# A change to a kernel

A Trainium2 kernel in raw Bass. Each change is traced through the code before it is run; then its result is given, and at the end why.

## The inputs

From the reference program:

~~~python
kernel_name = 'mk_xattn_ffn_d1_seqx_r8_98c636'
~~~

The reference program's inputs, by name, type and shape:

~~~text
x: float32 [4, 256, 128]
ctx_2048: float32 [4, 512, 256]
L0_xattn_Wq: float32 [128, 1024]
L0_xattn_Wkv: float32 [256, 2048]
L0_xattn_null_kv: float32 [2, 64]
L0_xattn_Wout: float32 [1024, 128]
L0_xattn_ln_scale: float32 [128]
L0_xattn_ln_bias: float32 [128]
L0_ffn_ln1_w: float32 [128]
L0_ffn_ln2_w: float32 [128]
L0_ffn_wq: float32 [128, 128]
L0_ffn_wk: float32 [128, 64]
L0_ffn_wv: float32 [128, 64]
L0_ffn_wo: float32 [128, 128]
L0_ffn_router_w: float32 [128, 8]
L0_ffn_w_gate: float32 [8, 128, 448]
L0_ffn_w_up: float32 [8, 128, 448]
L0_ffn_w_down: float32 [8, 448, 128]
~~~

## The kernel

This version passes the check below. Parts that the changes do not touch are left out, as marked.

~~~python
from contextlib import ExitStack
import concourse.bass as bass
from concourse import mybir
F32 = mybir.dt.float32
F32R = mybir.dt.float32r
BF16 = mybir.dt.bfloat16
U32 = mybir.dt.uint32
ALU = mybir.AluOpType
ACT = mybir.ActivationFunctionType
AX_X = mybir.AxisListType.X
P = 128
BANK = 512
B, N, D = 4, 256, 128
TOK = B * N
TT = TOK // P
QT = N // P
M, C = 512, 256
KT = M // P
CT = C // P
H, DH = 16, 64
# ... lines 21 to 23 left out
FH, KV, HD = 16, 8, 8
REP = FH // KV
F_SCALE = float(HD) ** -0.5
E, HID = 8, 448
PAIRS = E // 2
SLABS = 2 * HID // P
CH = TOK // BANK
LN_EPS, RMS_EPS = 1e-5, 1e-6
MASKED = -1e30
def f(ap):
    return ap.bitcast(F32)
def in_tiles(dram):
    return dram.rearrange("b (t p) d -> p (b t) d", p=P)
# ... lines 37 to 40 left out
        last = dve.bn_stats(stats[:, t, :], src(t))
# ... lines 42 to 44 left out
        last = dve.bn_aggr(mean_var[:, t, :], stats[:, t, :])
# ... lines 46 to 73 left out
        last = act.activation(k.cT_hi[:, i, :], src[:, :], ACT.Copy)
    elif kind == "k":
        last = act.activation(k.keys_hi[:, i, :], src[:, :], ACT.Copy)
    else:
        last = act.activation(values_of(k, i, t, 0), by_head(src[:, :]), ACT.Copy)
# ... lines 79 to 83 left out
        last = dve.tensor_tensor(k.cT_lo[:, i, :], src[:, :], f(k.cT_hi[:, i, :]), ALU.subtract)
    elif kind == "k":
        last = dve.tensor_tensor(k.keys_lo[:, i, :], src[:, :], f(k.keys_hi[:, i, :]), ALU.subtract)
    else:
        last = dve.tensor_tensor(values_of(k, i, t, 1), by_head(src[:, :]), f(values_of(k, i, t, 0)), ALU.subtract)
    last.then_inc(k.first_lo, 1)
def load_and_split(nc, k, dram):
    with ExitStack() as ctx:
        def sb(name, shape, dt=F32):
            return ctx.enter_context(nc.sbuf_tensor(name, shape, dt))
        def sem(name):
            return ctx.enter_context(nc.semaphore(name))
# ... lines 96 to 108 left out
        pT = [ctx.enter_context(nc.psum_tensor(f"p_xnT{i}", [P, BANK], F32)) for i in range(2)]
# ... lines 110 to 120 left out
        block = ctx.enter_context(nc.Block())
# ... lines 122 to 125 left out
        def _(sp):
            sp.dma_start(k.x[:, :, :], in_tiles(dram["x"])).then_inc(x_in, 16)
            sp.dma_start(k.ident[:, :], dram["identity"]).then_inc(const_in, 16)
            sp.dma_start(k.ctx_raw[:, :, :], dram["ctx_2048"][0, :, :].rearrange("(t p) c -> p t c", p=P)).then_inc(k.ctx_in, 16)
            for cols, done in ((KEY_COLS, wk_in), (VALUE_COLS, wv_in)):
                sp.dma_start(wkv_raw[:, :, cols], dram["L0_xattn_Wkv"][:, cols].rearrange("(c p) n -> p c n", p=P)).then_inc(done, 16)
                if cols is KEY_COLS:
                    sp.dma_start(wq_raw[:, :, :], dram["L0_xattn_Wq"].rearrange("c (h d) -> c h d", h=H)).then_inc(wq_in, 16)
            sp.dma_start(wout_raw[:, :, :], dram["L0_xattn_Wout"].rearrange("(p r) d -> r p d", r=P)).then_inc(wout_in, 16)
# ... lines 135 to 164 left out
        def _(pool):
            pool.memset(k.one[:, :], 1.0)
            pool.memset(k.inv_root[:, :], -0.5)
            pool.memset(nv_diag[:, :, :], 0.0).then_inc(diag_zero, 1)
            pool.wait_ge(x_var, 2)
            pool.tensor_scalar(shifted[:, :], mean_var[:, :, 1], LN_EPS, 1.0, ALU.add, ALU.mult).then_inc(x_shifted, 1)
            pool.wait_ge(x_shifted, 1)
            pool.tensor_tensor(rstd[:, :], shifted[:, :], k.inv_root[:, :].broadcast_to([P, TT]), ALU.pow).then_inc(x_rstd, 1)
            pool.wait_ge(wq_hi_s, 1)
            pool.tensor_tensor(k.wq_lo[:, :, :], wq_raw[:, :, :], f(k.wq_hi[:, :, :]), ALU.subtract)
            pool.wait_ge(wout_hi_s, 1)
            pool.tensor_tensor(k.wout_lo[:, :, :], wout_raw[:, :, :], f(k.wout_hi[:, :, :]), ALU.subtract)
# ... lines 177 to 216 left out
        def _(pe):
            def unit(n):
                _, out = first(n)
# ... lines 220 to 266 left out
        last = pe.transpose(out[:, t * P:(t + 1) * P], k.yT[:, b % 2, t * P:(t + 1) * P], k.ident[:, :])
# ... lines 268 to 271 left out
        last = pe.transpose(out[:, t * P:(t + 1) * P], k.h_rms[:, t, :], k.ident[:, :])
    last.then_inc(k.hT_ps, 1)
def project_qkv(pe, k, b, out):
    pe.wait_ge(k.hT_lo_s, b + 1)
    for t in range(QT):
        cols = slice(t * P, (t + 1) * P)
# ... lines 278 to 303 left out
        last = dve.scalar_tensor_tensor(k.y_tok[:, t % QT, :], k.y_tok[:, t % QT, :], k.mv_y[:, t, 0:1], k.scale_row[:, :],
                                        ALU.subtract, ALU.mult)
# ... lines 306 to 309 left out
        last = dve.scalar_tensor_tensor(k.x1[:, t, :], k.y_tok[:, t % QT, :], k.rstd_y[:, t:t + 1], k.x1[:, t, :],
                                        ALU.mult, ALU.add)
# ... lines 312 to 320 left out
        last = dve.tensor_scalar(k.h_rms[:, t % QT, :], k.x1[:, t, :], k.mv_x[:, t, 0:1], k.to_h[:, t:t + 1], ALU.subtract, ALU.mult)
# ... lines 322 to 336 left out
        last = engine.tensor_tensor(out[:, :, :, a:a + HD // 2], src[:, :, :, c:c + HD // 2],
                                    sin[:, :, :, a:a + HD // 2].broadcast_to([P, QT, n, HD // 2]), ALU.mult)
# ... lines 339 to 368 left out
def cross_attention(nc, k, dram):
    with ExitStack() as ctx:
        def sb(name, shape, dt=F32):
            return ctx.enter_context(nc.sbuf_tensor(name, shape, dt))
        def sem(name):
            return ctx.enter_context(nc.semaphore(name))
        def bank(name):
            return ctx.enter_context(nc.psum_tensor(name, [P, BANK], F32))
# ... lines 377 to 383 left out
        probs = sb("attn_probs", [P, 2, 2, QT, M])
# ... lines 385 to 390 left out
        s_bank, t_bank, unit_bank, out_bank = banks[0:4], banks[4:6], banks[6], banks[7]
# ... lines 392 to 428 left out
        def rows(i):
# ... lines 430 to 434 left out
        block = ctx.enter_context(nc.Block())
        @block.sync
        def _(sp):
# ... lines 438 to 456 left out
        def _(pe):
# ... lines 458 to 615 left out
        def _(act):
# ... lines 617 to 643 left out
            def exponential(g, t, i):
# ... lines 645 to 651 left out
                act.activation(probs[:, g % 2, i, t, :], score_bank(G, i)[:, :], ACT.Exp, bias=bias[:, t, h:h + 1], scale=X_SCALE,
                               accum_out=row_sum[:, t, h:h + 1]).then_inc(p_exp, 1)
# ... lines 654 to 726 left out
        def _(dve):
# ... lines 728 to 830 left out
        def _(pool):
# ... lines 832 to 869 left out
            def o_split(g):
# ... lines 871 to 877 left out
                pool.tensor_tensor(o_lo[:, g % O_KEPT, :], o_sum[:, g % 2, :], f(o_hi[:, g % O_KEPT, :]), ALU.subtract).then_inc(o_lo_s, 1)
            def null_split(s):
# ... lines 880 to 886 left out
                pool.tensor_tensor(p0T_lo[:, :], p0T[:, :], f(p0T_hi[:, :]), ALU.subtract).then_inc(p0_lo_s, 1)
# ... lines 888 to 899 left out
            pool.tensor_tensor(k.x1[:, :, :], k.x1[:, :, :], over_tiles(k.bias_row), ALU.add).then_inc(k.x_bias_s, 1)
# ... lines 901 to 921 left out
def stage_helpers(nc, ctx):
    def sb(name, shape, dt=F32):
        return ctx.enter_context(nc.sbuf_tensor(name, shape, dt))
    def sem(name):
        return ctx.enter_context(nc.semaphore(name))
    def bank(name, shape=(P, BANK)):
        return ctx.enter_context(nc.psum_tensor(name, list(shape), F32))
    return sb, sem, bank
def self_attention(nc, k, dram):
    with ExitStack() as ctx:
        sb, sem, bank = stage_helpers(nc, ctx)
# ... lines 933 to 935 left out
        SA = B * KV
# ... lines 937 to 948 left out
        HELD = 4
# ... lines 950 to 956 left out
        mask_in, consts_s, zero_s = sem("mask_in"), sem("consts_s"), sem("zero_s")
        q_hi_s, q_quad_s, k_quad_s, f_ps, qT_s, kT_s, v_s = (
            sem(f"{n}4") for n in ("q_hi_s", "q_quad_s", "k_quad_s", "f_ps", "qT_s", "kT_s", "v_s"))
        s_ps, max_s, p_exp, a_ps, b_ps, a_hi_s, b_hi_s, a_lo_s, b_lo_s, o_ps, o_s, tok_ps, sum_s, ao_s = (
            sem(f"{n}4") for n in ("s_ps", "max_s", "p_exp", "a_ps", "b_ps", "a_hi_s", "b_hi_s", "a_lo_s", "b_lo_s", "o_ps", "o_s",
                                   "tok_ps", "sum_s", "ao_s"))
        block = ctx.enter_context(nc.Block())
# ... lines 964 to 989 left out
        def key_heads(b):
            return rotated_keys(k, b).rearrange("p t g d -> p (t g) d").unsqueeze(2).broadcast_to([P, QT * KV, REP, HD])
        def query_slot(b, a):
            return q_quad[:, b % 2, :, :, a, :].rearrange("p t h d -> p (t h) d")
        def query_heads(b):
            return rotated_queries(k, b).rearrange("p t h d -> p (t h) d")
        def lane(G):
            return oT[LANE * (G % HELD):LANE * (G % HELD) + VW, G // HELD % 2, :]
        @block.sync
# ... lines 999 to 1004 stand in the diff
                if b >= 2:
                    pool.wait_ge(f_ps, (b - 1) * 4)
                pool.wait_ge(k.k_done, b + 1)
                for a in (0, 1):
                    last = pool.tensor_scalar(key_slot(b, a), key_heads(b), 1.0, 1.0, ALU.mult, ALU.mult)
                linked(pool, k, last)
                for a in (2, 3):
                    last = pool.tensor_tensor(key_slot(b, a), key_heads(b), f(key_slot(b, 0)), ALU.subtract)
                last.then_inc(k_quad_s, 1)
            def values(first, last_batch):
# ... lines 1015 to 1018 left out
                head, tail = dst[:, :, :, 0:HD], dst[:, :, :, HD:2 * HD]
                linked(pool, k, pool.tensor_scalar(head, raw, 1.0, 1.0, ALU.mult, ALU.mult))
                pool.tensor_tensor(tail, raw, f(head), ALU.subtract).then_inc(v_s, 1)
            def attention_out(h):
                pool.wait_ge(sum_s, h + 1)
                heads = slice(h % 2 * FH // 2, (h % 2 + 1) * FH // 2)
                for t in range(QT):
                    m = slice(t * REP * HELD, (t + 1) * REP * HELD)
                    last = pool.tensor_tensor(k.ao[:, h // 2 * QT + t, heads, :].rearrange("p (q j) d -> p j q d", j=REP),
                                              ao_sum[:, h % 2, m, :].rearrange("p (j q) d -> p j q d", j=REP),
                                              rinv[:, h % 2, m].rearrange("p (j q) -> p j q", j=REP).unsqueeze(3)
                                              .broadcast_to([P, REP, HELD, HD]), ALU.mult)
                last.then_inc(ao_s, 1)
# ... lines 1032 to 1058 left out
            attention_out(0)
            rotate_keys(pool, k, LATE_BATCH)
            values(LATE_BATCH, B)
            query_quads(3)
            key_quads(3)
            attention_out(1)
            split_pair(pool, k, 0, 0)
# ... lines 1066 to 1072 stand in the diff
            def bank_read(turn):
                if turn < 2:
                    return
                kind, which = holders[turn - 2]
                if kind == "probs":
                    pe.wait_ge(a_lo_s, which + 1)
                elif kind == "tokens":
                    pe.wait_ge(sum_s, which + 1)
                elif kind == "features":
                    b, u = which
                    pe.wait_ge(qT_s if u < 2 else kT_s, 2 * b + u % 2 + 1)
                elif kind == "y":
                    pe.wait_ge(k.y_tok_s, which + 1)
                elif kind == "h":
                    pe.wait_ge(k.hT_s, which + 1)
                else:
                    pe.wait_ge(k.qkv_s, which + 1)
# ... lines 1090 to 1140 left out
            def tokens_first(h):
                out = free_bank("tokens", h)
                pe.wait_ge(zero_s, 1)
                pe.wait_ge(o_s, HELD * (h + 1))
                for t in range(QT):
                    for j in range(REP):
                        last = pe.transpose(out[:, (t * REP + j) * P:(t * REP + j + 1) * P],
                                            oT[:, h % 2, j * N + t * P:j * N + (t + 1) * P], k.ident[:, :])
                last.then_inc(tok_ps, 1)
# ... lines 1150 to 1184 left out
        def _(act):
# ... lines 1186 to 1201 left out
            def probs_head(G):
# ... lines 1203 to 1207 left out
                act.activation(pT_hi[:, G % 2, 0:KEYS0], a_of("probs", G)[:, :], ACT.Copy).then_inc(a_hi_s, 1)
                act.wait_ge(b_ps, G + 1)
                act.activation(pT_hi[:, G % 2, KEYS0:], b_bank[:, 0:KEYS1], ACT.Copy).then_inc(b_hi_s, 1)
            def output_copy(G):
# ... lines 1212 to 1215 left out
                if G // HELD >= 2:
                    act.wait_ge(tok_ps, G // HELD - 1)
                act.activation(lane(G), o_bank[0:VW, :], ACT.Copy).then_inc(o_s, 1)
# ... lines 1219 to 1230 left out
            for s in STEPS:
                probs_head(s)
                extra(s)
                if s == -3:
# ... lines 1235 to 1237 left out
                    act.activation(mask[:, :], mask_f[:, :], ACT.Copy).then_inc(consts_s, 1)
                    act.activation(ident_b[:, :], k.ident[:, :], ACT.Copy).then_inc(consts_s, 1)
# ... lines 1240 to 1242 left out
        def _(dve):
# ... lines 1244 to 1255 left out
            def probs_tail(G):
                if not 0 <= G < SA:
                    return
                dve.wait_ge(a_hi_s, G + 1)
                if G >= 2:
                    dve.wait_ge(o_ps, G - 1)
                dve.tensor_tensor(pT_lo[:, G % 2, 0:KEYS0], a_of("probs", G)[:, :], f(pT_hi[:, G % 2, 0:KEYS0]), ALU.subtract)\
                    .then_inc(a_lo_s, 1)
# ... lines 1264 to 1269 left out
            def output_copy(G):
# ... lines 1271 to 1274 left out
                if G // HELD >= 2:
                    dve.wait_ge(tok_ps, G // HELD - 1)
                dve.tensor_copy(lane(G), o_bank[0:VW, :]).then_inc(o_s, 1)
            def attention_sums(h):
# ... lines 1279 to 1283 left out
                dve.reciprocal(rinv[:, h % 2, :], out[:, :, 2 * HD]).then_inc(sum_s, 1)
# ... lines 1285 to 1297 left out
            for a in (1, 3):
                last = dve.scalar_tensor_tensor(query_slot(0, a), query_heads(0), F_SCALE, f(query_slot(0, 0)), ALU.mult, ALU.subtract)
            last.then_inc(q_quad_s, 1)
            for s in STEPS:
                if s == -3:
                    y_moments(dve, k, LATE_BATCH)
                    for u in range(2, 4):
                        keys_first(0, u, s_bank[u])
                maxima(s + 2)
                probs_tail(s)
# ... lines 1308 to 1382 stand in the diff
                t = slice(4 * i, 4 * i + 4)
                pool.wait_ge(sq_s, i + 1)
# ... lines 1385 to 1394 stand in the diff
            def link(ins):
                count[0] += 1
                ins.then_inc(step, 1)
# ... lines 1398 to 1621 stand in the diff
        def sb(name, shape, dt=F32):
            return ctx.enter_context(nc.sbuf_tensor(name, shape, dt))
        k.x, k.ident = sb("x", [P, TT, D]), sb("ident", [P, P])
        k.one, k.inv_root = sb("one", [P, 1]), sb("inv_root", [P, 1])
        k.yT = sb("yT", [P, 2, N])
        k.bias_row, k.scale_row, k.ln2_row = (sb(n, [P, D]) for n in ("bias_row", "scale_row", "ln2_row"))
        k.wqkv, k.ln1_col = sb("wqkv", [P, FH + 2 * KV, HD]), sb("ln1_col", [P, 1])
        k.cos, k.sin = sb("cos", [P, QT, HD]), sb("sin", [P, QT, HD])
        k.wo, k.router, k.iota = sb("wo", [P, D]), sb("router", [P, E]), sb("iota", [P, E])
        k.x1 = k.x
# ... lines 1632 to 1640 left out
        (k.y_whole, k.x_bias_s, k.y_tok_ps, k.y_tok_s, k.y_var, k.y_rstd, k.x1_s, k.x1_var, k.pool_step, k.dve_step,
         k.to_h_s, k.h_s, k.hT_ps, k.hT_s, k.hT_lo_s, k.qkv_ps, k.qkv_s, k.q_done, k.k_done) = (
            ctx.enter_context(nc.semaphore(n)) for n in (
                "y_whole", "x_bias_s", "y_tok_ps", "y_tok_s", "y_var", "y_rstd", "x1_s", "x1_var", "pool_step", "dve_step",
                "to_h_s", "h_s", "hT_ps", "hT_s", "hT_lo_s", "qkv_ps", "qkv_s", "q_done", "k_done"))
        with ExitStack() as own:
            def sw(name, shape, dt=F32R):
                return own.enter_context(nc.sbuf_tensor(name, shape, dt))
# ... lines 1649 to 1658 left out
            k.ctx_in, k.first_ps, k.first_hi, k.first_lo = (
                own.enter_context(nc.semaphore(n)) for n in ("ctx_in", "first_ps", "first_hi", "first_lo"))
            load_and_split(nc, k, dram)
            cross_attention(nc, k, dram)
        k.z = sb("z", [P, TT, D])
        k.ao = sb("ao", [P, TT, FH, HD])
        k.gu_raw, k.dn_raw = sb("gu_raw", [P, 2, 2, HID]), sb("dn_raw", [P, SLABS, D])
        k.gu_hi, k.gu_lo = (sb(f"gu_{s}", [P, 2, 2, 2 * HID], F32R) for s in ("hi", "lo"))
# ... lines 1667 to 1677 stand in the diff
    cos, sin = np.cos(angle), np.sin(angle)
    hidden = np.triu(np.full((P, P), MASKED, np.float32), 1)
    return {
        "identity": np.eye(P, dtype=np.float32),
        "rope_cos": np.concatenate([cos, cos], -1).astype(np.float32),
        "rope_sin": np.concatenate([-sin, sin], -1).astype(np.float32),
        "causal": np.concatenate([hidden] * QT, -1),
        "expert_ids": np.arange(E, dtype=np.float32),
    }
def kernel(**inputs):
# ... lines 1688 to 1692 left out
    dram = {name: nc.dram_tensor(f"in_{name}", a.shape, mybir.dt.from_np(a.dtype), kind="ExternalInput").ap()
# ... lines 1694 to 1698 left out
~~~

## The check

Each version is built for the chip and then run in the instruction-level simulator with its race detector on. The run must end, and the outputs must be finite and agree with the reference within bounds. A version can fail by a data race, a semaphore race, a deadlock, NaN or inf, wrong values, a read of memory that it has not written, or a refusal by the build. The simulator fills memory that was never written with NaN and refuses most reads of bytes that still belong to an earlier tile.

## Change 1, to the kernel above

~~~diff
--- before.py
+++ after.py
@@ -999,6 +999,8 @@
         def _(sp):
             sp.dma_start(mask_f[:, :], dram["causal"]).then_inc(mask_in, 16)
             fetch_pair(sp, k, dram, 0)
+            sp.wait_ge(k.split_s, 1)
+            fetch_pair(sp, k, dram, 1)
         @block.gpsimd
         def _(pool):
             def key_quads(b):
@@ -1066,7 +1068,9 @@
             attention_out(2)
             attention_out(3)
             z(range(TT))
-            for h in range(4, SA // HELD):
+            attention_out(4)
+            split_pair(pool, k, 1, 1)
+            for h in range(5, SA // HELD):
                 attention_out(h)
         @block.tensor
         def _(pe):
@@ -1308,75 +1312,219 @@
                 extra(s)
                 probs_tail_1(s)
                 output_copy(s - 1)
-def residual(pe, k, c, x, first):
-    for t in range(4):
-        last = pe.matmul(k.d_bank[c][:, t * P:(t + 1) * P], x[:, 4 * c + t, :], k.ident[:, :],
-                         start=first and t == 0, stop=not first and t == 3)
-    return last
-def route(nc, k, dram):
+def fetch_pair(sp, k, dram, g):
+    for which, name in enumerate(("L0_ffn_w_gate", "L0_ffn_w_up")):
+        sp.dma_start(k.gu_raw[:, which, :, :], dram[name][bass.ds(2 * g, 2), :, :].rearrange("e d m -> d e m"))\
+            .then_inc(k.raw_in, 16)
+    rows = dram["L0_ffn_w_down"].rearrange("(g e) m d -> g (e m) d", e=2)
+    sp.dma_start(k.dn_raw[:, :, :], rows[bass.ds(g, 1), :, :].rearrange("g (s r) d -> r (g s) d", r=P)).then_inc(k.raw_in, 16)
+def split_part(pool, k, g, slot, part, free=None):
+    raw_gu = k.gu_raw[:, :, :, :].rearrange("p a e m -> p a (e m)")
+    if part == 0:
+        pool.wait_ge(k.raw_in, (g + 1) * 48)
+        if free is not None:
+            pool.wait_ge(*free)
+        pool.tensor_tensor(k.dn_hi[:, slot, :, :], k.dn_raw[:, :, :], k.one[:, :].unsqueeze(2).broadcast_to([P, SLABS, D]),
+                           ALU.mult)
+    elif part == 1:
+        pool.tensor_scalar(k.gu_hi[:, slot, :, :], raw_gu, 1.0, 1.0, ALU.mult, ALU.mult).then_inc(k.hi_made, 1)
+    elif part == 2:
+        pool.wait_ge(k.hi_made, g + 1)
+        pool.tensor_tensor(k.gu_lo[:, slot, :, :], raw_gu, f(k.gu_hi[:, slot, :, :]), ALU.subtract)
+    else:
+        pool.tensor_tensor(k.dn_lo[:, slot, :, :], k.dn_raw[:, :, :], f(k.dn_hi[:, slot, :, :]), ALU.subtract)\
+            .then_inc(k.split_s, 1)
+def split_pair(pool, k, g, slot):
+    for part in range(4):
+        split_part(pool, k, g, slot, part)
+def route_and_experts(nc, k, dram, out):
     with ExitStack() as ctx:
         sb, sem, bank = stage_helpers(nc, ctx)
         aoT, h2T = sb("aoT", [P, TOK]), sb("h2T", [P, TOK])
+        h2T_hi, h2T_lo = sb("h2T_hi", [P, TOK], F32R), sb("h2T_lo", [P, TOK], F32R)
+        x2, x_sum = sb("x2", [P, TT, D]), sb("x_sum", [P, TT, D])
         sq, h2 = sb("sq5", [P, TT, D]), sb("h2", [P, TT, D])
         sum_sq, mean_sq, rrms = sb("sum_sq5", [P, TT]), sb("mean_sq5", [P, TT]), sb("rrms5", [P, TT])
-        logits, expd, probs, pick, pick2 = (sb(n, [P, TT, E]) for n in ("logits", "expd", "probs", "pick", "pick2"))
+        logits, expd, probs, pick, pick2, weights = (
+            sb(n, [P, TT, E]) for n in ("logits", "expd", "probs", "pick", "pick2", "weights"))
         top, top_at, top_at_f = sb("top", [P, TT, 8]), sb("top_at", [P, TT, 8], U32), sb("top_at_f", [P, TT, 2])
         lmax, lsum, lrec, tsum, trec = (sb(n, [P, TT]) for n in ("lmax", "lsum", "lrec", "tsum", "trec"))
         topn = sb("topn", [P, TT, 2])
-        pT = [bank(f"p_aoT{i}") for i in range(2)]
-        pA = [bank(f"p_att{i}", (P, 4, D)) for i in range(2)]
-        pH = pT
-        pL = bank("p_logits", (P, TT, E))
-        aoT_ps, aoT_s, att_ps, x2_s, sq_s, mean_s, rrms_s, h2_s, h2T_ps, h2T_s, h2T_hi_s, logit_ps, shifted_s, exp_s, step = (
+        KEPT, LATE, LAG, F_KEPT = 5, 5, 3, 3
+        wT = sb("wT", [E, TOK])
+        wide = sb("wide", [P, E, TOK])
+        gate, act_f = sb("gate", [P, 2, BANK]), sb("act_f", [P, F_KEPT, BANK])
+        act_hi, act_lo = sb("act_hi", [P, KEPT, BANK], F32R), sb("act_lo", [P, KEPT, BANK], F32R)
+        y_w, acc = sb("y_w", [P, 2, BANK]), sb("acc", [P, CH, BANK])
+        res = sq
+        g_bank, u_bank = ([bank(f"{n}_bank{i}") for i in range(3)] for n in "gu")
+        y_bank = [bank(f"y_bank{i}") for i in range(2)]
+        def by_tile(b):
+            return b[:, :].rearrange("p (t d) -> p t d", t=4)
+        aoT_bank, att_bank, h2T_bank = g_bank[0:2], u_bank[0:2], (g_bank[2], u_bank[2])
+        w_bank, out_bank = y_bank, g_bank[0:2]
+        logit_bank = y_bank[0][:, 0:TT * E].rearrange("p (t e) -> p t e", t=TT)
+        aoT_ps, aoT_s, att_ps, x2_s, sq_s, mean_s, rrms_s, h2_s, h2T_ps, h2T_s, hi_s, lo_s, logit_ps, shifted_s, exp_s, step = (
             sem(f"{n}5") for n in ("aoT_ps", "aoT_s", "att_ps", "x2_s", "sq_s", "mean_s", "rrms_s", "h2_s", "h2T_ps", "h2T_s",
-                                   "h2T_hi_s", "logit_ps", "shifted_s", "exp_s", "step"))
+                                   "h2T_hi_s", "h2T_lo_s", "logit_ps", "shifted_s", "exp_s", "step"))
+        weights_s, wT_ps, wT_s, x_sum_s, out_ps, out_s = (
+            sem(n) for n in ("weights_s", "wT_ps", "wT_s", "x_sum_s", "out_ps", "out_s"))
+        rows, rows_out = nc.dram_tensor("weight_rows", (E, TOK), F32).ap(), sem("rows_out")
+        wide_in = [sem(f"wide_in{g}") for g in range(PAIRS)]
+        res_s = [sem(f"res_s{c}") for c in range(CH)]
+        gu_ps, silu_s, weighed_s, mul_s, a_hi_s, a_lo_s, down_ps, y_out_s, added_s = (
+            sem(n) for n in ("gu_ps", "silu_s", "weighed_s", "mul_s", "a_hi_s", "a_lo_s", "down_ps", "y_out_s", "added_s"))
         block = ctx.enter_context(nc.Block())
+        MIXED, SPLIT = HID // P, HID % P
+        U, UNITS_ALL = CH * SLABS, PAIRS * CH * SLABS
+        YS = PAIRS * CH * 2
+        def where(n):
+            return n // U, n % U // SLABS, n % SLABS
+        def last_slab(i):
+            return i // 2 * SLABS + (MIXED, SLABS - 1)[i % 2]
+        def sum_done(n):
+            place = n % SLABS
+            return 2 * (n // SLABS) + (place == SLABS - 1) if n >= 0 and place in (MIXED, SLABS - 1) else None
         def half(i):
             return range(4 * i, 4 * i + 4)
+        @block.sync
+        def _(sp):
+            sp.wait_ge(wT_s, CH)
+            sp.dma_start(rows, wT[:, :]).then_inc(rows_out, 16)
+            sp.wait_ge(rows_out, 16)
+            for g in range(PAIRS):
+                for e in (2 * g, 2 * g + 1):
+                    sp.dma_start(wide[:, e, :], rows[e, :].partition_broadcast(P)).then_inc(wide_in[g], 16)
+                if g + 2 < PAIRS:
+                    sp.wait_ge(k.split_s, g + 2)
+                    fetch_pair(sp, k, dram, g + 2)
+            for c in range(CH):
+                sp.wait_ge(res_s[c], 1)
+                sp.dma_start(in_tiles(out)[:, 4 * c:4 * c + 4, :], res[:, 4 * c:4 * c + 4, :]).then_inc(out_s, 16)
+            sp.wait_ge(out_s, CH * 16)
         @block.tensor
         def _(pe):
             for i in range(2):
                 for t in half(i):
-                    last = pe.transpose(pT[i][:, (t % 4) * P:(t % 4 + 1) * P],
+                    last = pe.transpose(aoT_bank[i][:, (t % 4) * P:(t % 4 + 1) * P],
                                         k.ao[:, t, :, :].rearrange("p h d -> p (h d)"), k.ident[:, :])
                 last.then_inc(aoT_ps, 1)
             for i in range(2):
                 pe.wait_ge(aoT_s, i + 1)
                 for t in half(i):
-                    last = pe.matmul(pA[i][:, t % 4, :], aoT[:, t * P:(t + 1) * P], k.wo[:, :], start=True, stop=True)
+                    last = pe.matmul(by_tile(att_bank[i])[:, t % 4, :], aoT[:, t * P:(t + 1) * P], k.wo[:, :], start=True, stop=True)
                 last.then_inc(att_ps, 1)
-            for i in range(2):
-                pe.wait_ge(x2_s, i + 1)
-                residual(pe, k, i, k.x2, True)
             for i in range(2):
                 pe.wait_ge(h2_s, i + 1)
                 for t in half(i):
-                    last = pe.transpose(pH[i][:, (t % 4) * P:(t % 4 + 1) * P], h2[:, t, :], k.ident[:, :])
+                    last = pe.transpose(h2T_bank[i][:, (t % 4) * P:(t % 4 + 1) * P], h2[:, t, :], k.ident[:, :])
                 last.then_inc(h2T_ps, 1)
-            for i in range(2):
-                pe.wait_ge(h2T_s, i + 1)
-                for t in half(i):
-                    last = pe.matmul(pL[:, t, :], h2T[:, t * P:(t + 1) * P], k.router[:, :], start=True, stop=True)
-            last.then_inc(logit_ps, 1)
+            def router_logits():
+                for i in range(2):
+                    pe.wait_ge(h2T_s, i + 1)
+                    for t in half(i):
+                        last = pe.matmul(logit_bank[:, t, :], h2T[:, t * P:(t + 1) * P], k.router[:, :], start=True, stop=True)
+                last.then_inc(logit_ps, 1)
+            def gate_up(n):
+                g, c, s = where(n)
+                if n % U == 0:
+                    pe.wait_ge(k.split_s, g + 1)
+                if n < U and n % SLABS == 0:
+                    pe.wait_ge(lo_s, c + 1)
+                if n == 2:
+                    pe.wait_ge(h2T_s, CH)
+                if n >= 3:
+                    pe.wait_ge(silu_s, n - 2)
+                    pe.wait_ge(mul_s, n - 2)
+                for which, out in ((0, g_bank[n % 3]), (1, u_bank[n % 3])):
+                    for m, (w, x) in enumerate(((k.gu_hi, h2T_hi), (k.gu_hi, h2T_lo), (k.gu_lo, h2T_hi))):
+                        last = pe.matmul(out[:, :], w[:, g % 2, which, s * P:(s + 1) * P],
+                                         x[:, c * BANK:(c + 1) * BANK], start=m == 0, stop=m == 2)
+                last.then_inc(gu_ps, 1)
+            def down(n):
+                g, c, s = where(n)
+                pe.wait_ge(a_lo_s, n + 1)
+                first, second = 2 * (n // SLABS), 2 * (n // SLABS) + 1
+                if s == 0 and first >= 2:
+                    pe.wait_ge(y_out_s, first - 1)
+                if s == MIXED and second >= 2:
+                    pe.wait_ge(y_out_s, second - 1)
+                if n < SLABS and s in (0, MIXED):
+                    pe.wait_ge(wT_s, CH)
+                for m, (w, x) in enumerate(((k.dn_hi, act_hi), (k.dn_hi, act_lo), (k.dn_lo, act_hi))):
+                    if s == MIXED:
+                        pe.matmul(y_bank[0][:, :], w[0:SPLIT, g % 2, s, :], x[0:SPLIT, n % KEPT, :], start=False, stop=m == 2)
+                        last = pe.matmul(y_bank[1][:, :], w[SPLIT:P, g % 2, s, :], x[SPLIT:P, n % KEPT, :], start=m == 0, stop=False)
+                    else:
+                        last = pe.matmul(y_bank[s > MIXED][:, :], w[:, g % 2, s, :], x[:, n % KEPT, :], start=s == 0 and m == 0,
+                                         stop=s == SLABS - 1 and m == 2)
+                last.then_inc(down_ps, 1)
+            def weights_first():
+                pe.wait_ge(weights_s, 1)
+                for t in range(TT):
+                    last = pe.transpose(w_bank[t // 4][0:E, (t % 4) * P:(t % 4 + 1) * P], weights[:, t, :], k.ident[:, :])
+                    if t % 4 == 3:
+                        last.then_inc(wT_ps, 1)
+            def tokens_first(c):
+                pe.wait_ge(added_s, YS - (CH - 1 - c) * 2)
+                pe.wait_ge(silu_s, UNITS_ALL)
+                pe.wait_ge(mul_s, UNITS_ALL)
+                for t in range(4):
+                    last = pe.transpose(out_bank[c][:, t * P:(t + 1) * P], acc[:, c, t * P:(t + 1) * P],
+                                        k.ident[:, :])
+                last.then_inc(out_ps, 1)
+            for n in range(UNITS_ALL + LAG):
+                if n < UNITS_ALL:
+                    gate_up(n)
+                if n == 0:
+                    router_logits()
+                if n == LATE:
+                    weights_first()
+                    for held in range(LATE - LAG):
+                        down(held)
+                if n >= LATE:
+                    down(n - LAG)
+            for c in range(CH):
+                tokens_first(c)
         @block.scalar
         def _(act):
             for i in range(2):
                 act.wait_ge(aoT_ps, i + 1)
-                act.activation(aoT[:, i * BANK:(i + 1) * BANK], pT[i][:, :], ACT.Copy).then_inc(aoT_s, 1)
+                act.activation(aoT[:, i * BANK:(i + 1) * BANK], aoT_bank[i][:, :], ACT.Copy).then_inc(aoT_s, 1)
             for i in range(2):
                 act.wait_ge(x2_s, i + 1)
                 for t in half(i):
-                    last = act.activation(sq[:, t, :], k.x2[:, t, :], ACT.Square, accum_out=sum_sq[:, t:t + 1])
+                    last = act.activation(sq[:, t, :], x2[:, t, :], ACT.Square, accum_out=sum_sq[:, t:t + 1])
                 last.then_inc(sq_s, 1)
             for i in range(2):
                 act.wait_ge(h2T_ps, i + 1)
-                act.activation(h2T[:, i * BANK:(i + 1) * BANK], pH[i][:, :], ACT.Copy).then_inc(h2T_s, 1)
-            act.wait_ge(h2T_s, 2)
+                act.activation(h2T_hi[:, i * BANK:(i + 1) * BANK], h2T_bank[i][:, :], ACT.Copy).then_inc(hi_s, 1)
             for i in range(2):
-                last = act.activation(k.h2T_hi[:, i * BANK:(i + 1) * BANK], h2T[:, i * BANK:(i + 1) * BANK], ACT.Copy)
-                last.then_inc(h2T_hi_s, 1)
+                act.wait_ge(lo_s, i + 1)
+                act.activation(h2T[:, i * BANK:(i + 1) * BANK], h2T_bank[i][:, :], ACT.Copy).then_inc(h2T_s, 1)
             act.wait_ge(shifted_s, 1)
             act.activation(expd[:, :, :], logits[:, :, :], ACT.Exp).then_inc(exp_s, 1)
+            def weights_first():
+                for c in range(CH):
+                    act.wait_ge(wT_ps, c + 1)
+                    act.activation(wT[:, c * BANK:(c + 1) * BANK], w_bank[c][0:E, :], ACT.Copy).then_inc(wT_s, 1)
+            def silu(n):
+                act.wait_ge(gu_ps, n + 1)
+                if n >= 2:
+                    act.wait_ge(mul_s, n - 1)
+                act.activation(gate[:, n % 2, :], g_bank[n % 3][:, :], ACT.Silu).then_inc(silu_s, 1)
+            def head(n):
+                act.wait_ge(mul_s, n + 1)
+                if n >= KEPT:
+                    act.wait_ge(down_ps, n - KEPT + 1)
+                act.activation(act_hi[:, n % KEPT, :], act_f[:, n % F_KEPT, :], ACT.Copy).then_inc(a_hi_s, 1)
+            for n in range(UNITS_ALL + 1):
+                if n < UNITS_ALL:
+                    silu(n)
+                if n >= 1:
+                    head(n - 1)
+                if n == LATE - 1:
+                    weights_first()
         @block.gpsimd
         def _(pool):
             for i in range(2):
@@ -1385,10 +1533,21 @@
                 pool.tensor_scalar(mean_sq[:, t], sum_sq[:, t], 1.0 / D, RMS_EPS, ALU.mult, ALU.add).then_inc(mean_s, 1)
                 pool.wait_ge(mean_s, i + 1)
                 pool.tensor_tensor(rrms[:, t], mean_sq[:, t], k.inv_root[:, :].broadcast_to([P, TT // 2]), ALU.pow).then_inc(rrms_s, 1)
-            for i in range(2):
-                cols = slice(i * BANK, (i + 1) * BANK)
-                pool.wait_ge(h2T_hi_s, i + 1)
-                pool.tensor_tensor(k.h2T_lo[:, cols], h2T[:, cols], f(k.h2T_hi[:, cols]), ALU.subtract)
+            def add(i):
+                c = i // 2 % CH
+                pool.wait_ge(y_out_s, i + 1)
+                if i // 2 < CH and i % 2 == 0:
+                    pool.tensor_scalar(acc[:, c, :], y_w[:, i % 2, :], 1.0, 1.0, ALU.mult, ALU.mult).then_inc(added_s, 1)
+                else:
+                    pool.wait_ge(added_s, i)
+                    pool.tensor_tensor(acc[:, c, :], acc[:, c, :], y_w[:, i % 2, :], ALU.add).then_inc(added_s, 1)
+            for i in range(YS):
+                add(i)
+                g, part = i // 4 + 1, i % 4
+                if i >= 4 and g < PAIRS:
+                    split_part(pool, k, g, g % 2, part, (down_ps, (g - 1) * U))
+                if i == YS - 4:
+                    pool.tensor_tensor(x_sum[:, :, :], k.x1[:, :, :], x2[:, :, :], ALU.add).then_inc(x_sum_s, 1)
         @block.vector
         def _(dve):
             count = [0]
@@ -1398,224 +1557,82 @@
                 dve.wait_ge(step, count[0])
             for i in range(2):
                 dve.wait_ge(att_ps, i + 1)
-                dve.tensor_tensor(k.x2[:, 4 * i:4 * i + 4, :], k.z[:, 4 * i:4 * i + 4, :], pA[i][:, :, :], ALU.add).then_inc(x2_s, 1)
+                dve.tensor_tensor(x2[:, 4 * i:4 * i + 4, :], k.z[:, 4 * i:4 * i + 4, :], by_tile(att_bank[i]), ALU.add).then_inc(x2_s, 1)
             for i in range(2):
                 dve.wait_ge(x2_s, i + 1)
                 dve.wait_ge(rrms_s, i + 1)
                 for t in half(i):
-                    last = dve.scalar_tensor_tensor(h2[:, t, :], k.x2[:, t, :], rrms[:, t:t + 1], k.ln2_row[:, :], ALU.mult, ALU.mult)
+                    last = dve.scalar_tensor_tensor(h2[:, t, :], x2[:, t, :], rrms[:, t:t + 1], k.ln2_row[:, :], ALU.mult, ALU.mult)
                 last.then_inc(h2_s, 1)
-            def wide(col, n=E):
+            for i in range(2):
+                cols = slice(i * BANK, (i + 1) * BANK)
+                dve.wait_ge(hi_s, i + 1)
+                dve.tensor_tensor(h2T_lo[:, cols], h2T_bank[i][:, :], f(h2T_hi[:, cols]), ALU.subtract).then_inc(lo_s, 1)
+            def broad(col, n=E):
                 return col.unsqueeze(2).broadcast_to([P, TT, n])
-            dve.wait_ge(logit_ps, 1)
-            link(dve.tensor_reduce(lmax[:, :], pL[:, :, :], AX_X, ALU.max))
-            dve.tensor_tensor(logits[:, :, :], pL[:, :, :], wide(lmax[:, :]), ALU.subtract).then_inc(shifted_s, 1)
-            dve.wait_ge(exp_s, 1)
-            link(dve.tensor_reduce(lsum[:, :], expd[:, :, :], AX_X, ALU.add))
-            link(dve.reciprocal(lrec[:, :], lsum[:, :]))
-            link(dve.tensor_tensor(probs[:, :, :], expd[:, :, :], wide(lrec[:, :]), ALU.mult))
-            for t in range(TT):
-                last = dve.max(top[:, t, :], probs[:, t, :])
-            link(last)
-            for t in range(TT):
-                last = dve.max_index(top_at[:, t, :], top[:, t, :], probs[:, t, :])
-            link(last)
-            dve.tensor_copy(top_at_f[:, :, :], top_at[:, :, 0:2])
-            link(dve.tensor_tensor(tsum[:, :], top[:, :, 0], top[:, :, 1], ALU.add))
-            link(dve.reciprocal(trec[:, :], tsum[:, :]))
-            link(dve.tensor_tensor(topn[:, :, :], top[:, :, 0:2], wide(trec[:, :], 2), ALU.mult))
-            ids = k.iota[:, :].unsqueeze(1).broadcast_to([P, TT, E])
-            for i, one in enumerate((pick, pick2)):
-                last = dve.tensor_tensor(one[:, :, :], ids, wide(top_at_f[:, :, i]), ALU.is_equal)
-            link(last)
-            for i, one in enumerate((pick, pick2)):
-                last = dve.tensor_tensor(one[:, :, :], one[:, :, :], wide(topn[:, :, i]), ALU.mult)
-            link(last)
-            link(dve.tensor_tensor(k.weights[:, :, :], pick[:, :, :], pick2[:, :, :], ALU.add))
-def fetch_pair(sp, k, dram, g):
-    for which, name in enumerate(("L0_ffn_w_gate", "L0_ffn_w_up")):
-        sp.dma_start(k.gu_raw[:, which, :, :], dram[name][bass.ds(2 * g, 2), :, :].rearrange("e d m -> d e m"))\
-            .then_inc(k.raw_in, 16)
-    rows = dram["L0_ffn_w_down"].rearrange("(g e) m d -> g (e m) d", e=2)
-    sp.dma_start(k.dn_raw[:, :, :], rows[bass.ds(g, 1), :, :].rearrange("g (s r) d -> r (g s) d", r=P)).then_inc(k.raw_in, 16)
-def split_pair(pool, k, g, slot, free=None):
-    pool.wait_ge(k.raw_in, (g + 1) * 48)
-    if free is not None:
-        pool.wait_ge(*free)
-    pool.tensor_tensor(k.dn_hi[:, slot, :, :], k.dn_raw[:, :, :], k.one[:, :].unsqueeze(2).broadcast_to([P, SLABS, D]),
-                       ALU.mult)
-    pool.tensor_scalar(k.gu_hi[:, slot, :, :], k.gu_raw[:, :, :, :].rearrange("p a e m -> p a (e m)"), 1.0, 1.0,
-                       ALU.mult, ALU.mult).then_inc(k.hi_made, 1)
-    pool.wait_ge(k.hi_made, g + 1)
-    pool.tensor_tensor(k.gu_lo[:, slot, :, :], k.gu_raw[:, :, :, :].rearrange("p a e m -> p a (e m)"),
-                       f(k.gu_hi[:, slot, :, :]), ALU.subtract)
-    pool.tensor_tensor(k.dn_lo[:, slot, :, :], k.dn_raw[:, :, :], f(k.dn_hi[:, slot, :, :]), ALU.subtract)\
-        .then_inc(k.split_s, 1)
-def experts(nc, k, dram, out):
-    with ExitStack() as ctx:
-        sb, sem, bank = stage_helpers(nc, ctx)
-        wcol = sb("wcol", [P, E, TT])
-        wide = sb("wide", [P, E, TOK])
-        wide_mix = sb("wide_mix", [P, 2, TOK])
-        up_w = sb("up_w", [P, 2, BANK])
-        gate = sb("gate", [P, 2, BANK])
-        act_f = sb("act_f", [P, 2, BANK])
-        act_hi, act_lo = sb("act_hi", [P, 2, BANK], F32R), sb("act_lo", [P, 2, BANK], F32R)
-        warm = sb("warm", [P, 1])
-        sumT, res = sb("sumT", [P, TOK]), sb("res", [P, TT, D])
-        g_bank, u_bank = ([bank(f"{n}_bank{i}") for i in range(3)] for n in "gu")
-        d_bank = k.d_bank
-        w_bank = g_bank + u_bank
-        wcol_s, w_ps, w_s, w_s2, mix_s, sum_ps, out_ps, out_s = (
-            sem(n) for n in ("wcol_s", "w_ps", "w_s", "w_s2", "mix_s", "sum_ps", "out_ps", "out_s"))
-        sumT_s, res_s = ([sem(f"{n}{c}") for c in range(CH)] for n in ("sumT_s", "res_s"))
-        gu_ps, silu_s, weighed_s, mul_s, a_hi_s, a_lo_s, down_ps = (
-            sem(n) for n in ("gu_ps", "silu_s", "weighed_s", "mul_s", "a_hi_s", "a_lo_s", "down_ps"))
-        U = CH * SLABS
-        ROWS = E * CH
-        block = ctx.enter_context(nc.Block())
-        MIXED, SPLIT = HID // P, HID % P
-        PARTS = (slice(0, SPLIT), slice(SPLIT, P))
-        def where(n):
-            return n // U, (n % U) // SLABS, n % SLABS
-        @block.sync
-        def _(sp):
-            with sp.Fori(1, PAIRS) as g:
-                sp.wait_ge(k.split_s, g)
-                fetch_pair(sp, k, dram, g)
+            def shifted_logits():
+                dve.wait_ge(logit_ps, 1)
+                link(dve.tensor_reduce(lmax[:, :], logit_bank, AX_X, ALU.max))
+                dve.tensor_tensor(logits[:, :, :], logit_bank, broad(lmax[:, :]), ALU.subtract).then_inc(shifted_s, 1)
+            def routing_probs():
+                dve.wait_ge(exp_s, 1)
+                link(dve.tensor_reduce(lsum[:, :], expd[:, :, :], AX_X, ALU.add))
+                link(dve.reciprocal(lrec[:, :], lsum[:, :]))
+                link(dve.tensor_tensor(probs[:, :, :], expd[:, :, :], broad(lrec[:, :]), ALU.mult))
+                for t in range(TT):
+                    last = dve.max(top[:, t, :], probs[:, t, :])
+                link(last)
+            def routing_picks():
+                for t in range(TT):
+                    last = dve.max_index(top_at[:, t, :], top[:, t, :], probs[:, t, :])
+                link(last)
+                dve.tensor_copy(top_at_f[:, :, :], top_at[:, :, 0:2])
+                link(dve.tensor_tensor(tsum[:, :], top[:, :, 0], top[:, :, 1], ALU.add))
+            def routing_weights():
+                link(dve.reciprocal(trec[:, :], tsum[:, :]))
+                link(dve.tensor_tensor(topn[:, :, :], top[:, :, 0:2], broad(trec[:, :], 2), ALU.mult))
+                ids = k.iota[:, :].unsqueeze(1).broadcast_to([P, TT, E])
+                for i, one in enumerate((pick, pick2)):
+                    last = dve.tensor_tensor(one[:, :, :], ids, broad(top_at_f[:, :, i]), ALU.is_equal)
+                link(last)
+                for i, one in enumerate((pick, pick2)):
+                    last = dve.tensor_tensor(one[:, :, :], one[:, :, :], broad(topn[:, :, i]), ALU.mult)
+                link(last)
+                dve.tensor_tensor(weights[:, :, :], pick[:, :, :], pick2[:, :, :], ALU.add).then_inc(weights_s, 1)
+            def product(n):
+                g, c, s = where(n)
+                dve.wait_ge(gu_ps, n + 1)
+                if n >= F_KEPT:
+                    dve.wait_ge(a_lo_s, n - F_KEPT + 1)
+                dve.wait_ge(silu_s, n + 1)
+                dve.tensor_tensor(act_f[:, n % F_KEPT, :], u_bank[n % 3][:, :], gate[:, n % 2, :], ALU.mult).then_inc(mul_s, 1)
+            def tail(n):
+                dve.wait_ge(a_hi_s, n + 1)
+                dve.tensor_tensor(act_lo[:, n % KEPT, :], act_f[:, n % F_KEPT, :], f(act_hi[:, n % KEPT, :]), ALU.subtract).then_inc(a_lo_s, 1)
+            def weigh(i):
+                g, c, _ = where(last_slab(i))
+                dve.wait_ge(down_ps, last_slab(i) + 1)
+                dve.wait_ge(wide_in[g], 2 * 16)
+                if i >= 2:
+                    dve.wait_ge(added_s, i - 1)
+                dve.tensor_tensor(y_w[:, i % 2, :], y_bank[i % 2][:, :], wide[:, 2 * g + i % 2, c * BANK:(c + 1) * BANK], ALU.mult)\
+                    .then_inc(y_out_s, 1)
+            def finished(c):
+                dve.wait_ge(out_ps, c + 1)
+                dve.wait_ge(x_sum_s, 1)
+                dve.tensor_tensor(res[:, 4 * c:4 * c + 4, :], by_tile(out_bank[c]), x_sum[:, 4 * c:4 * c + 4, :], ALU.add).then_inc(res_s[c], 1)
+            shifted_logits()
+            for n in range(UNITS_ALL + LAG + 2):
+                if n < UNITS_ALL:
+                    product(n)
+                if 1 <= n <= UNITS_ALL:
+                    tail(n - 1)
+                if n < 3:
+                    (routing_probs, routing_picks, routing_weights)[n]()
+                if sum_done(n - LAG - 2) is not None:
+                    weigh(sum_done(n - LAG - 2))
             for c in range(CH):
-                sp.wait_ge(res_s[c], 1)
-                sp.dma_start(in_tiles(out)[:, 4 * c:4 * c + 4, :], res[:, 4 * c:4 * c + 4, :]).then_inc(out_s, 16)
-            sp.wait_ge(out_s, CH * 16)
-        @block.gpsimd
-        def _(pool):
-            split_pair(pool, k, 1, 1)
-            with pool.Fori(1, PAIRS // 2) as g:
-                for slot in range(2):
-                    split_pair(pool, k, g * 2 + slot, slot, (down_ps, (g * 2 + slot - 1) * U))
-        @block.tensor
-        def _(pe):
-            def weight_row(r):
-                e, c = divmod(r, CH)
-                if r >= len(w_bank):
-                    pe.wait_ge(*((w_s, (r - 6) // 2 + 1) if r % 2 == 0 else (w_s2, (r - 6) // 2 + 1)))
-                for t in range(4):
-                    last = pe.transpose(w_bank[r % 6][:, t * P:(t + 1) * P],
-                                        wcol[:, e, 4 * c + t:4 * c + t + 1].broadcast_to([P, P]), k.ident[:, :])
-                last.then_inc(w_ps, 1)
-            pe.wait_ge(wcol_s, 1)
-            for r in range(ROWS):
-                weight_row(r)
-            pe.wait_ge(w_s, ROWS // 2)
-            pe.wait_ge(w_s2, ROWS // 2)
-            with pe.Fori(0, PAIRS // 2) as g:
-                def gate_up(n):
-                    slot, c, s = where(n)
-                    if n >= 3:
-                        pe.wait_ge(silu_s, g * 2 * U + n - 2)
-                        pe.wait_ge(weighed_s, g * 2 * U + n - 2)
-                    for which, out in ((0, g_bank[n % 3]), (1, u_bank[n % 3])):
-                        for m, (w, x) in enumerate(((k.gu_hi, k.h2T_hi), (k.gu_hi, k.h2T_lo), (k.gu_lo, k.h2T_hi))):
-                            last = pe.matmul(out[:, :], w[:, slot, which, s * P:(s + 1) * P],
-                                             x[:, c * BANK:(c + 1) * BANK], start=m == 0, stop=m == 2)
-                    last.then_inc(gu_ps, 1)
-                def down(n):
-                    slot, c, s = where(n)
-                    pe.wait_ge(a_lo_s, g * 2 * U + n + 1)
-                    for m, (w, x) in enumerate(((k.dn_hi, act_hi), (k.dn_hi, act_lo), (k.dn_lo, act_hi))):
-                        last = pe.matmul(d_bank[c][:, :], w[:, slot, s, :], x[:, n % 2, :], start=False, stop=False)
-                    last.then_inc(down_ps, 1)
-                for n in range(2 * U + 2):
-                    if n < 2 * U:
-                        if n % U == 0:
-                            pe.wait_ge(k.split_s, g * 2 + n // U + 1)
-                        gate_up(n)
-                    if n >= 2:
-                        down(n - 2)
-            for c in range(CH):
-                residual(pe, k, c, k.x1, False).then_inc(sum_ps, 1)
-            for c in range(CH):
-                pe.wait_ge(sumT_s[c], 1)
-                for t in range(4):
-                    last = pe.transpose(g_bank[c][:, t * P:(t + 1) * P], sumT[:, c * BANK + t * P:c * BANK + (t + 1) * P],
-                                        k.ident[:, :])
-                last.then_inc(out_ps, 1)
-        @block.scalar
-        def _(act):
-            act.activation(warm[:, :], k.one[:, :], ACT.Silu)
-            for r in range(0, ROWS, 2):
-                e, c = divmod(r, CH)
-                act.wait_ge(w_ps, r + 1)
-                act.activation(wide[:, e, c * BANK:(c + 1) * BANK], w_bank[r % 6][:, :], ACT.Copy).then_inc(w_s, 1)
-            act.wait_ge(w_s, ROWS // 2)
-            act.wait_ge(w_s2, ROWS // 2)
-            with act.Fori(0, PAIRS // 2) as g:
-                def mix(slot, i):
-                    w = wide[PARTS[i], bass.ds(g * 4 + slot * 2 + i, 1), :].rearrange("p e n -> p (e n)")
-                    act.activation(wide_mix[PARTS[i], slot, :], w, ACT.Copy).then_inc(mix_s, 1)
-                def silu(n):
-                    act.wait_ge(gu_ps, g * 2 * U + n + 1)
-                    if n >= 2:
-                        act.wait_ge(mul_s, g * 2 * U + n - 1)
-                    act.activation(gate[:, n % 2, :], g_bank[n % 3][:, :], ACT.Silu).then_inc(silu_s, 1)
-                def head(n):
-                    act.wait_ge(mul_s, g * 2 * U + n + 1)
-                    if n >= 2:
-                        act.wait_ge(down_ps, g * 2 * U + n - 1)
-                    act.activation(act_hi[:, n % 2, :], act_f[:, n % 2, :], ACT.Copy).then_inc(a_hi_s, 1)
-                for n in range(2 * U + 1):
-                    if n >= 1:
-                        head(n - 1)
-                    if n < 2 * U:
-                        silu(n)
-                        if n % U < 2:
-                            mix(n // U, n % U)
-            act.wait_ge(sum_ps, 1)
-            act.activation(sumT[:, 0:BANK], d_bank[0][:, :], ACT.Copy).then_inc(sumT_s[0], 1)
-            act.wait_ge(out_ps, 1)
-            act.activation(res[:, 0:4, :], g_bank[0][:, :].rearrange("p (t d) -> p t d", t=4), ACT.Copy).then_inc(res_s[0], 1)
-        @block.vector
-        def _(dve):
-            dve.tensor_copy(wcol[:, :, :], k.weights[:, :, :].rearrange("p t e -> p e t")).then_inc(wcol_s, 1)
-            for r in range(1, ROWS, 2):
-                e, c = divmod(r, CH)
-                dve.wait_ge(w_ps, r + 1)
-                dve.tensor_copy(wide[:, e, c * BANK:(c + 1) * BANK], w_bank[r % 6][:, :]).then_inc(w_s2, 1)
-            dve.wait_ge(w_s, ROWS // 2)
-            dve.wait_ge(w_s2, ROWS // 2)
-            with dve.Fori(0, PAIRS // 2) as g:
-                def weigh(n):
-                    slot, c, s = where(n)
-                    dve.wait_ge(gu_ps, g * 2 * U + n + 1)
-                    if n >= 2:
-                        dve.wait_ge(mul_s, g * 2 * U + n - 1)
-                    if s == MIXED:
-                        dve.wait_ge(mix_s, g * 4 + slot * 2 + 2)
-                        w = wide_mix[:, slot, c * BANK:(c + 1) * BANK]
-                    else:
-                        w = wide[:, bass.ds(g * 4 + slot * 2 + (s > MIXED), 1), c * BANK:(c + 1) * BANK].rearrange("p e n -> p (e n)")
-                    last = dve.tensor_tensor(up_w[:, n % 2, :], u_bank[n % 3][:, :], w, ALU.mult)
-                    last.then_inc(weighed_s, 1)
-                def product(n):
-                    if n >= 2:
-                        dve.wait_ge(a_lo_s, g * 2 * U + n - 1)
-                    dve.wait_ge(silu_s, g * 2 * U + n + 1)
-                    dve.wait_ge(weighed_s, g * 2 * U + n + 1)
-                    dve.tensor_tensor(act_f[:, n % 2, :], up_w[:, n % 2, :], gate[:, n % 2, :], ALU.mult).then_inc(mul_s, 1)
-                def tail(n):
-                    dve.wait_ge(a_hi_s, g * 2 * U + n + 1)
-                    dve.tensor_tensor(act_lo[:, n % 2, :], act_f[:, n % 2, :], f(act_hi[:, n % 2, :]), ALU.subtract).then_inc(a_lo_s, 1)
-                for n in range(2 * U + 1):
-                    if n < 2 * U:
-                        weigh(n)
-                    if n >= 1:
-                        tail(n - 1)
-                    if n < 2 * U:
-                        product(n)
-            dve.wait_ge(sum_ps, 2)
-            dve.tensor_copy(sumT[:, BANK:TOK], d_bank[1][:, :]).then_inc(sumT_s[1], 1)
-            dve.wait_ge(out_ps, 2)
-            dve.tensor_copy(res[:, 4:8, :], g_bank[1][:, :].rearrange("p (t d) -> p t d", t=4)).then_inc(res_s[1], 1)
+                finished(c)
 def build(nc, dram, out):
     k = Kernel()
     with ExitStack() as ctx:
@@ -1667,11 +1684,7 @@
         k.dn_hi, k.dn_lo = (sb(f"dn_{s}", [P, 2, SLABS, D], F32R) for s in ("hi", "lo"))
         k.raw_in, k.hi_made, k.split_s = (ctx.enter_context(nc.semaphore(n)) for n in ("raw_in", "hi_made", "split_s"))
         self_attention(nc, k, dram)
-        k.d_bank = [ctx.enter_context(nc.psum_tensor(f"d_bank{c}", [P, BANK], F32)) for c in range(CH)]
-        k.x2, k.weights = sb("x2", [P, TT, D]), sb("weights", [P, TT, E])
-        k.h2T_hi, k.h2T_lo = sb("h2T_hi", [P, TOK], F32R), sb("h2T_lo", [P, TOK], F32R)
-        route(nc, k, dram)
-        experts(nc, k, dram, out)
+        route_and_experts(nc, k, dram, out)
 def shape_constants():
     import numpy as np
     angle = np.arange(N, dtype=np.float32)[:, None] * (1.0 / 10000.0 ** (np.arange(0, HD, 2, dtype=np.float32) / HD)).astype(np.float32)
~~~

### Trace

1. Hunks in order.
- Self-attention sync queue: `sp.wait_ge(k.split_s, 1)`, then `fetch_pair(sp, k, dram, 1)` into `gu_raw`/`dn_raw`, counted on `raw_in`.
- Self-attention pool: `split_pair(pool, k, 1, 1)` between `attention_out(4)` and the rest.
- `residual`, `route` and `experts` go. `split_pair` is cut into four `split_part` pieces, and `route_and_experts` merges the two stages.
- Its queues: SP writes `wT` to DRAM `rows` and broadcasts into `wide`. PE runs `gate_up` with `down` lagging by 3 units. ACT has `silu`/`head`, DVE has `product`/`tail`/`weigh`, and pool has `add` with split parts interleaved.
- PSUM: `g_bank` 3, `u_bank` 3, `y_bank` 2, with aliases for the routing phase.
- `build`: `d_bank`, `x2`, `weights` and `h2T_hi`/`h2T_lo` move inside the stage.

2. Does the earlier fetch overwrite raw weights still being read? `split_s` reaches 1 on `dn_lo`, the last reader of pair 0 on the pool. Its engine is FIFO per core, so the earlier reads of the same partitions are finished. `split_pair(pool, k, 1, 1)` then waits `raw_in` for 96; the second 48 starts only after the first 48 was consumed, so no other increments can meet that wait. Slot 1 has no earlier user.

3. Space. PSUM is 3 + 3 + 2 = 8 banks, exactly full, with `d_bank` gone. In SBUF the stage adds `wide` 32 KiB, `act_hi`/`act_lo` 20 KiB, about 16 KiB of transposed h and 16 KiB of token buffers; the visible total is near 180 KiB per partition, below the roughly 208 KiB usable. Some persistent allocations are left out, but the margin is wide.

4. Routing aliases. `gate_up(0)` writes `g_bank[0]` and `u_bank[0]`, earlier `aoT_bank[0]` and `att_bank[0]`. ACT's reads are covered by PE's `aoT_s` waits. DVE's read is covered by `h2_s`, since DVE waits `x2_s` before making h2. `gate_up(2)` takes `h2T_bank`; `pe.wait_ge(h2T_s, CH)` covers ACT's last copy, and ACT waited `lo_s` before that copy, so DVE's read is covered too. ACT and DVE read one h2T bank in turn, through `hi_s` then `lo_s`.

5. `y_bank[0]` holds logits, then transposed weights, then sums. DVE's logit reads precede `shifted_s`, which leads through `exp_s` to `weights_s`, the wait of PE's `weights_first`. `down(0)` and `down(3)` wait `wT_s` for 2. `y_bank[1]` opens its group at slab 3 with `start=m == 0`, and `y_bank[0]` opens at slab 0. The 64-row halves of slab 3 go to different banks, so the row-tile bank conflict described by the Trainium skill's PSUM page is avoided.

6. Early pipeline, run by hand. PE n=5: `gate_up(5)` needs `silu_s` 3 and `mul_s` 3. `weights_first` needs `weights_s`, which DVE posts in its n=2 trip after `product(2)` and `tail(1)`. ACT at n=4 runs `silu(4)`, `head(3)`, then copies `wT`. Could ACT block here while PE needs it? PE's `gate_up(5)` asks only for silu 3, already done. Then `down(0)`, `down(1)`, `down(2)` need `a_lo_s` 1 to 3, reached by DVE's n=3 trip. The start-up runs.

7. Slot reuse. `act_f` has 3 slots and `product(n)` waits `a_lo_s` n-2, so `tail(n-3)` has finished. `act_hi` has 5 slots and `head(n)` waits `down_ps` n-4, meaning `down(n-5)`; `act_lo` inherits that through `a_hi_s`. `gate` has 2 slots with `mul_s` n-1. At n=10 these ask for `tail(7)`, `product(8)` and `down(5)`, all issued earlier.

8. Weights through DRAM: `rows` is written, `rows_out` 16 is awaited, then both broadcasts post to `wide_in[g]`, awaited at 32. `weigh(0)` needs `wide_in[0]`, which depends only on `wT_s`. This feed is ordered.

9. Pool's split schedule against PE. Constants: SLABS = 7, CH = 2, U = 14, PAIRS = 4, YS = 16, UNITS_ALL = 56. The pool loop does `add(i)` first, then `g, part = i // 4 + 1, i % 4`. Pair 2 is therefore split at i = 4, 5, 6, 7 as parts 0, 1, 2, 3. Only part 3 increments: `k.dn_lo... .then_inc(k.split_s, 1)`, taking `split_s` from 2 to 3. Part 0 waits `down_ps` 14 and `raw_in` 144; SP fetches pair 2 after `split_s` 2, so part 0 can proceed.

10. What does `add(7)` need? `pool.wait_ge(y_out_s, 8)`, which is `weigh(7)`. There `last_slab(7)` = 3*7 + 6 = 27, and DVE waits `down_ps` for 28, so `down(27)` must have completed.

11. When does PE issue `down(27)`? The loop calls `gate_up(n)` first and `down(n - LAG)` after it, with LAG = 3. `down(27)` belongs to trip n = 30. Trip n = 28 begins with `gate_up(28)`: 28 % 14 == 0 and g = 2, so it executes `pe.wait_ge(k.split_s, 3)`. At that point the last down issued is `down(24)`, and `down_ps` can reach only 25.

12. Is there another source of that increment? `add(4)`, `add(5)` and `add(6)` need downs 17, 20 and 24, all issued by trip 27, so parts 0 to 2 run. Part 3 stands behind `add(7)` on the same pool queue. Pairs 0 and 1 gave `split_s` exactly 2, and nothing else printed increments it. The cycle: PE waits for `split_s` 3; pool waits for `y_out_s` 8; DVE cannot reach `weigh(7)` without `down(27)`; `down(27)` is behind PE's wait.

13. Remaining places, briefly. The same shape would recur for pair 3: part 3 at i = 11 needs `down(41)`, while `gate_up(42)` precedes it. The tail waits (`added_s` 14 and 16, `silu_s` 56, `mul_s` 56) are never reached. `res = sq` is reused long after the h2 phase.

14. Weighing: the aliases and ring buffers reached before unit 28 are closed by the waits named. The cycle between `gate_up(28)` and split part 3 comes from program order alone and holds on every schedule. The forecast is that the run stops with PE, pool and DVE waiting on each other near the end of pair 1.

Verdict before the run: it deadlocks (chance of passing: 3 in 100).

### Result

The version deadlocked.

~~~text
DeadlockException: Deadlock detected!
simulate(): machine quiescent with 5 timeline(s) still parked — deadlock:
  Core 0: PL waits for DVE, DVE waits for PE, PE waits for PL.
  Core 0: PL is stuck at I-9910 (EventSemaphore, just before kernel.py:1543): y_out_s (Sem252) is 6 and must be >= 7. DVE I-10215 (TensorTensor, kernel.py:1618) would add 1, but comes 7 instructions after I-10202, where DVE is stuck; 9 more instructions would add to it.
  Core 0: DVE is stuck at I-10202 (EventSemaphore, just before kernel.py:1608): gu_ps (Sem245) is 28 and must be >= 29. PE I-9144 (Matmult, kernel.py:1441) would add 1, but comes 6 instructions after I-9138, where PE is stuck; 27 more instructions would add to it.
  Core 0: PE is stuck at I-9138 (EventSemaphore, just before kernel.py:1441): split_s (Sem191) is 2 and must be >= 3. PL I-9917 (TensorTensor, kernel.py:1335) would add 1, but comes 5 instructions after I-9910, where PL is stuck; 1 more instruction would add to it.
  Core 0: SP is stuck at I-8732 (DMACopy, kernel.py:1317): split_s (Sem191) is 2 and must be >= 3. PL I-9917 (TensorTensor, kernel.py:1335) would add 1, but comes 5 instructions after I-9910, where PL is stuck; 1 more instruction would add to it.
  Core 0: ACT is stuck at I-9709 (EventSemaphore, just before kernel.py:1515): gu_ps (Sem245) is 28 and must be >= 29. PE I-9144 (Matmult, kernel.py:1441) would add 1, but comes 6 instructions after I-9138, where PE is stuck; 27 more instructions would add to it.
~~~

## Trying a fix

Step 12 found this cycle. PL stops one add earlier: `add(6)` needs `y_out_s` 7, while `weigh(6)` follows `product(28)`, where DVE waits for `gu_ps` 29; PE waits for `split_s` 3. All four parts must follow `add(5)` at the latest, and `add(9)` for pair 3.

~~~diff
--- before.py
+++ after.py
@@ -1544,7 +1544,8 @@
             for i in range(YS):
                 add(i)
-                g, part = i // 4 + 1, i % 4
-                if i >= 4 and g < PAIRS:
-                    split_part(pool, k, g, g % 2, part, (down_ps, (g - 1) * U))
+                g, turn = i // 4 + 1, i % 4
+                if i >= 4 and g < PAIRS and turn < 2:
+                    for part in (2 * turn, 2 * turn + 1):
+                        split_part(pool, k, g, g % 2, part, (down_ps, (g - 1) * U))
                 if i == YS - 4:
                     pool.tensor_tensor(x_sum[:, :, :], k.x1[:, :, :], x2[:, :, :], ALU.add).then_inc(x_sum_s, 1)
~~~

`weigh(5)` runs in DVE trip 25 and `weigh(9)` in trip 39, before units 28 and 42, so both pairs are split in time. Part 0 still waits for `down_ps` 14 or 28, and the fetches keep their `split_s` order. No space or count changes. The remaining risk is a race or wrong value that the deadlock hid, in the final sums or in left-out lines. Chance of passing: 88 in 100.

The patched version passed the check.

The run confirms that the cycle is gone and that the start-up, the buffer reuse and the final sums pass; the patched version was not run on a chip. The patch cures the fault for pairs 2 and 3 and keeps every split and wait of the change. It gives up the even spread of one part behind each add, since `add(5)` and `add(9)` now follow two parts. The printed code shows no other place to mend.

## Why change 1 failed

The deciding rule, from code and message, is that an in-order queue cannot pass a wait whose increment depends on its own later instruction. Before the change, pool's `split_pair` loop had no adds in front of it: it waited only for raw data, freed slots and its own `hi_made`, all of which earlier work supplied.

A chip would hang too: the Trainium skill's hang page lists unsatisfiable semaphore waits as a cause (not run).

The trace in hindsight. The forecast was right. Steps 9 to 12 decided it: the third increment of `split_s` lies behind adds that PE's own stop at `gate_up(28)` starves.

Step 12 is false in detail. "so parts 0 to 2 run": only parts 0 and 1 run. `down(24)` is issued in PE trip 27, but `weigh(6)` belongs to DVE trip 29. The same step's "pool waits for `y_out_s` 8" is false as well: pool stops at `add(6)`, which waits for 7. DVE stops at `product(28)`, on `gu_ps` 29, and not on the missing `down(27)`. Step 1 also has a false detail: `d_bank` does not move inside the stage, the diff removes it.

For pair 3, step 13's `down(41)` recounts correctly, but pool would already stop at `add(10)`, whose `weigh(10)` falls in DVE trip 43, behind `product(42)`; the patched version lacks that cycle. Its passing run also bears out the start-up, space and buffer reuse of steps 3 to 8.

To carry over. When work that releases a later stage is interleaved behind consumer steps on one queue, find the trip of every queue in which each consumer's input is issued, including the lag of the engine in between, and compare it with the trip that waits for the release.
